# A change to a kernel

A Trainium2 kernel in raw Bass. Each change is traced through the code before it is run; then its result is given, and at the end why.

## The inputs

From the reference program:

~~~python
kernel_name = 'mk_lm_tower_d1_tok_ids1024_r4_e821d6'
~~~

The reference program's inputs, by name, type and shape:

~~~text
x: int32 [8, 512]
L0_tok_codebook: float32 [2048, 256]
L0_tok_W1: float32 [256, 1024]
L0_tok_b1: float32 [1024]
L0_tok_W2: float32 [1024, 256]
L0_tok_b2: float32 [256]
L0_attn_Wq: float32 [128, 1024]
L0_attn_Wk: float32 [128, 256]
L0_attn_Wv: float32 [128, 256]
L0_attn_Wo: float32 [1024, 256]
L0_attn_q_phase_angle: float32 [16]
L0_attn_alibi_log_slopes: float32 [16]
L0_ffn_U1: float32 [256, 64]
L0_ffn_V1: float32 [64, 1024]
L0_ffn_b1: float32 [1024]
L0_ffn_U2: float32 [1024, 64]
L0_ffn_V2: float32 [64, 256]
L0_ffn_b2: float32 [256]
~~~

## The kernel

This version passes the check below. Parts that the changes do not touch are left out, as marked.

~~~python
import concourse.bass as bass
from concourse import mybir
from contextlib import ExitStack
F32 = mybir.dt.float32
F32R = mybir.dt.float32r
I32 = mybir.dt.int32
U32 = mybir.dt.uint32
ALU = mybir.AluOpType
ACT = mybir.ActivationFunctionType
P = 128
ROWS, DIM, HID = 2048, 256, 1024
B, T = 8, 512
NT = T // P
HEADS, D, KVH = 16, 64, 4
REP = HEADS // KVH
PAIRS = HEADS // 2
RANK, FF = 64, 1024
KD = DIM // P
KH = HID // P
KF = FF // P
EPS = 1e-5
TRI = T * (NT + 1) // 2
ROW = DIM + P + KVH * D
MASKED = 1e30
LEAST_SLOPE = 1e-10
Q_AT = {3: 0, 0: 512, 2: 640, 1: 1024}
P_AT = {3: 0, 0: 513, 2: 642, 1: 1027}
K_AT = {0: 0, 1: 512, 3: 896, 2: 1024}
Q_ORDER = (3, 2, 0, 1)
SUM_AT = {q: n for n, q in enumerate(Q_ORDER)}
UNITS = ((3,), (2, 0), (1,))
UNIT_AT = {3: 0, 2: 0, 0: 384, 1: 0}
UNIT_DONE = (2, 6, 8)
PAIR_ORDER = [(q, e, u) for u in range(len(UNITS)) for e in range(2) for q in UNITS[u]]
PAIR_NO = {(q, e): n for n, (q, e, u) in enumerate(PAIR_ORDER)}
def lm_tower(nc, x, codebook, W1, b1, W2, b2, Wq, Wk, Wv, Wo, angle, log_slope, U1, V1, c1, U2, V2, c2, out):
    table = nc.dram_tensor("token_table", (ROWS, ROW), F32, kind="Internal").ap()
    early_rows = nc.dram_tensor("early_rows", (ROWS, DIM + P), F32, kind="Internal").ap()
    early_values = nc.dram_tensor("early_values", (ROWS, KVH * D), F32, kind="Internal").ap()
    with ExitStack() as ctx:
        def sem(name):
            return ctx.enter_context(nc.semaphore(name))
        def sb(name, shape, dt=F32):
            return ctx.enter_context(nc.sbuf_tensor(name, shape, dt))
# ... lines 45 to 68 left out
        ps = ctx.enter_context(nc.psum_tensor("ps", [P, 8 * 512], F32))
        def bank(n):
            return ps[:, n * 512:(n + 1) * 512]
# ... lines 72 to 75 left out
def token_table(nc, part, env):
    g = env
    bank, ident, causal, slope = g["bank"], g["ident"], g["causal"], g["slope"]
    def sem(name):
        return part.enter_context(nc.semaphore(name))
    def sb(name, shape, dt=F32):
        return part.enter_context(nc.sbuf_tensor(name, shape, dt))
    CH = 512
    NC = ROWS // CH
    STEPS = NC * KH
    BEHIND, HID_RING = 2, 4
# ... lines 87 to 122 left out
    def hid_bank(n):
        return bank(n % 2)
    def ct_bank(k):
        return bank(2 + k)
    def row_bank(t):
        return bank(4 + t)[:, 0:DIM]
    def twice(t, n):
        return t.rearrange("p (n d) -> p n d", n=n).unsqueeze(2).broadcast_to([P, n, 2, D])
    def w1_part(n):
        return n % KD, slice(n // KD * HID // 2, (n // KD + 1) * HID // 2)
# ... lines 133 to 140 left out
    TURN_AT, VALUES_AT = 6, 7
    with nc.Block() as block:
        @block.sync
        def _(sp):
            def load_rows(i):
                if i >= 2:
                    sp.wait_ge(ct_full, KD * (i - 1))
                sp.dma_start(rows[:, i % 2, :, :], g["codebook"][i * CH:(i + 1) * CH, :].rearrange("(t p) n -> p t n", p=P))\
                    .then_inc(rows_in[i % 2], 16)
# ... lines 150 to 178 left out
            def step(ins):
                steps[0] += 1
                ins.then_inc(pool_step, 1)
                pool.wait_ge(pool_step, steps[0])
# ... lines 183 to 216 left out
            def ct_highs(i):
                for k in range(KD):
                    act.wait_ge(ct_full, KD * i + k + 1)
                    if i >= 2:
                        act.wait_ge(hid_full, KH * (i - 1))
                    act.activation(ct_hi[:, i % 2, k, :], ct_bank(k), ACT.Copy).then_inc(ct_high, 1)
            def tok_highs(i):
                act.wait_ge(tok_full, i + 1)
                if i >= 1:
                    act.wait_ge(v_full, 2 * i)
                act.activation(tok_hi, ct_bank(0), ACT.Copy).then_inc(tok_high, 1)
            def keep_values(i):
                if i >= 1:
                    act.wait_ge(g["values_in"], 16 * i)
                    act.wait_ge(g["right_in"], 16 * i)
                for n in range(2):
                    act.wait_ge(v_full, 2 * i + n + 1)
                    act.activation(vals[:, 2 * n:2 * n + 2, :], ct_bank(1 - n).rearrange("p (t c) -> p t c", t=2),
                                   ACT.Copy).then_inc(v_kept, 1)
# ... lines 236 to 274 left out
        def _(dve):
            steps = [0]
            def step(ins):
                steps[0] += 1
                ins.then_inc(v_step, 1)
                dve.wait_ge(v_step, steps[0])
            def ct_lows(i):
                for k in range(KD):
                    dve.wait_ge(ct_high, KD * i + k + 1)
                    dve.tensor_tensor(ct_lo[:, i % 2, k, :], ct_bank(k), ct_hi[:, i % 2, k, :].bitcast(F32), ALU.subtract)\
                        .then_inc(ct_low, 1)
            def keep_rows(i):
                for n in range(2):
# ... lines 288 to 297 left out
                    dve.tensor_tensor(made[:, 2 * n:2 * n + 2, 0:DIM], both,
                                      b2_row[:, :].unsqueeze(1).broadcast_to([P, 2, DIM]), ALU.add).then_inc(row_kept, 1)
            def norm_front(i):
                dve.wait_ge(row_kept, 2 * i + 2)
                if i >= 1:
                    dve.wait_ge(guess_done, i)
                for t in range(NT):
                    ins = dve.bn_stats(row_stats[:, t, :], made[:, t, 0:DIM])
                step(ins)
                for t in range(NT):
                    ins = dve.bn_aggr(row_mv[:, t, :], row_stats[:, t, :])
                step(ins)
                dve.tensor_scalar(var[:, :], row_mv[:, :, 1], EPS, None, ALU.add).then_inc(var_done, 1)
            def norm_back(i):
                dve.wait_ge(guess_done, i + 1)
# ... lines 313 to 326 left out
            def tok_lows(i):
                dve.wait_ge(tok_high, i + 1)
                dve.tensor_tensor(tok_lo, ct_bank(0), tok_hi.bitcast(F32), ALU.subtract).then_inc(tok_low, 1)
# ... lines 330 to 343 left out
            for n in range(STEPS):
# ... lines 345 to 365 left out
                if n in halves:
# ... lines 367 to 369 left out
                    if n == 6:
                        low.then_inc(wv_low, 1)
                if n == 13:
                    dve.wait_ge(trig_out, 3)
# ... lines 374 to 402 left out
        def _(pe):
            def turn_rows(i):
                pe.wait_ge(rows_in[i % 2], 16 * (i // 2 + 1))
                if i >= 1:
                    pe.wait_ge(ct_low, KD * i)
                if i >= 3:
                    pe.wait_ge(v_kept, 2 * (i - 2))
                for k in range(KD):
                    for t in range(NT):
                        mm = pe.transpose(ct_bank(k)[:, t * P:(t + 1) * P], rows[:, i % 2, t, k * P:(k + 1) * P], ident[:, :])
                    mm.then_inc(ct_full, 1)
            def first_product(n):
# ... lines 415 to 420 left out
                for k in range(KD):
                    if n == 0 or n == KH // 2:
                        pe.wait_ge(w1_low, n // (KH // 2) * KD + k + 1)
                    pe.matmul(hid_bank(n), w1_hi[:, k, cols], ct_hi[:, i % 2, k, :], start=k == 0, stop=False)
# ... lines 425 to 443 left out
            def turn_tokens(i):
                pe.wait_ge(tok_normed, i + 1)
                pe.wait_ge(ct_low, KD * min(i + 3, NC))
                for t in range(NT):
                    mm = pe.transpose(ct_bank(0)[:, t * P:(t + 1) * P], tokens[t], ident[:, :])
                mm.then_inc(tok_full, 1)
            def make_values(i):
                pe.wait_ge(tok_low, i + 1)
                pe.wait_ge(wv_low, 1)
                for t in range(NT):
                    dst = ct_bank(1 - t // 2)[:, t % 2 * DIM:(t % 2 + 1) * DIM]
                    at = slice(t * P, (t + 1) * P)
                    pe.matmul(dst, tok_hi[:, at], wv_hi, start=True, stop=False)
                    pe.matmul(dst, tok_lo[:, at], wv_hi, start=False, stop=False)
                    mm = pe.matmul(dst, tok_hi[:, at], wv_lo, start=False, stop=True)
                    if t % 2 == 1:
                        mm.then_inc(v_full, 1)
# ... lines 461 to 468 left out
                    second_product(n - BEHIND)
                if KH <= n < STEPS and n % KH == TURN_AT:
                    turn_tokens(n // KH - 1)
                if KH <= n < STEPS and n % KH == VALUES_AT:
                    make_values(n // KH - 1)
            for n in range(30):
                pe.matmul(hid_bank(1), w1_hi[:, 0, 0:P], w1_hi[:, 0, 0:CH], start=True, stop=True)
ALL = B * HEADS
O_RING = 10
FF_RING = 4
ALL_PAIRS = ALL // 2
P_RING = 4
SLOTS = ALL_PAIRS + 2
def early(t):
    i, j = divmod(t, PAIRS)
    out = []
    if t + 1 < ALL_PAIRS:
        out.append(("q", t + 1, 0))
    if 1 <= i < B and j in (2, 3):
        out.append(("w", i - 1, 2 * (j - 2)))
    return out
def middle(t):
    i, j = divmod(t, PAIRS)
    return [({5: "y", 6: "u", 7: "d"}[j], i - 1, 0)] if 1 <= i < B and j in (5, 6, 7) else []
def late(t):
    i, j = divmod(t, PAIRS)
    out = []
    if t % 2 == 0 and t // 2 + 1 < ALL // REP:
        out.append(("k", t // 2 + 1, 0))
    if i + 1 < B and j == 3:
        out.append(("x", i + 1, 0))
    if 1 <= i < B:
        b = i - 1
        if j in (2, 3):
            out.append(("w", b, 2 * (j - 2) + 1))
        if j == 5:
            out.append(("y", b, 1))
        if j == 6:
            out += [("f", b, m) for m in range(4)]
            for m in (4, 6):
                out += [("g", b, m - 4), ("g", b, m - 3), ("f", b, m), ("f", b, m + 1)]
            out += [("g", b, m) for m in range(4, KF)]
        if j == 7:
            out.append(("d", b, 1))
    return out
def burst(t):
    return ("f", t // PAIRS - 1, 0) in late(t)
def layer(nc, part, env):
    g = env
    ident, causal, slope, bank, idx = g["ident"], g["causal"], g["slope"], g["bank"], g["idx"]
    def sem(name):
        return part.enter_context(nc.semaphore(name))
    def sb(name, shape, dt=F32):
        return part.enter_context(nc.sbuf_tensor(name, shape, dt))
# ... lines 523 to 542 left out
    turn_ps = g["ps"][:, 2 * 512:2 * 512 + TRI]
    o_bank, a_bank, c_bank = bank(5), bank(6), bank(7)
    y_bank = (c_bank, a_bank)
    rows_in, stored = sem("rows_in"), sem("stored")
    first_rows_in, first_values_in = sem("first_rows_in"), sem("first_values_in")
# ... lines 548 to 559 left out
    o_high, o_low = sem("o_high"), sem("o_low")
    w_full, h_added = sem("w_full"), sem("h_added")
    u_full, u_high, u_low = sem("u_full"), sem("u_high"), sem("u_low")
    ff_full, ff_made, ff_used = sem("ff_full"), sem("ff_made"), sem("ff_used")
    z_high, z_low = sem("z_high"), sem("z_low")
    d_full, d_added = sem("d_full"), sem("d_added")
    end_var, end_guess, end_xn = sem("end_var"), sem("end_guess"), sem("end_xn")
    end_y_full, end_y_high, end_y_low = sem("end_y_full"), sem("end_y_high"), sem("end_y_low")
    end_u_full, end_u_high, end_u_low = sem("end_u_full"), sem("end_u_high"), sem("end_u_low")
    end_f_full, end_f_made, end_g_full = sem("end_f_full"), sem("end_f_made"), sem("end_g_full")
    end_z_high, end_z_low, end_d_full, end_d_added = (sem("end_z_high"), sem("end_z_low"), sem("end_d_full"),
                                                      sem("end_d_added"))
    opening = [("x", 0, 0), ("k", 0, 0), ("q", 0, 0)]
    home = {("x", 0, 0): c_bank, ("q", 0, 0): bank(4)}
    every = [("k", 0, 0)] + [use for t in range(SLOTS) for use in early(t) + middle(t) + late(t)]
    def bank_of(kind, n, m):
        if (kind, n, m) in home:
            return home[kind, n, m]
        if kind in "qx" or (kind, m) in (("y", 1), ("f", 2), ("f", 6)) or kind == "k" and n % 2 == 0:
            return a_bank
        return c_bank
    before = {}
    for shared in (a_bank, c_bank):
        uses = [use for use in every if bank_of(*use) is shared and (use[0] not in "fg" or use[0] == "f" and use[2] in (2, 6)
                                                                    or use[0] == "g" and use[2] == 0)]
        before.update(zip(uses[1:], uses))
    emptied = {"q": lambda p, m: (q_low, p + 1), "k": lambda c, m: (k_low, c + 1),
               "x": lambda b, m: (x_low, b + 1),
               "w": lambda b, t: (h_added, NT * b + t + 1),
               "y": lambda b, k: (y_low, KD * b + k + 1), "u": lambda b, m: (u_low, b + 1),
               "f": lambda b, m: (ff_made, KF * b + m + 1),
               "g": lambda b, m: (z_low, b + 1), "d": lambda b, n: (d_added, 2 * b + n + 1)}
    def f_bank(n, m):
        return (bank(0), bank(1), a_bank, o_bank)[m % 4]
    def last_w(m):
        return bank(m)
    HALF = T // 2
    end_y = [g["ps"][:, a * 512:(a + 2) * 512].rearrange("p (k n) -> p k n", k=KD)[:, :, 0:HALF] for a in (6, 2)]
    end_u = [bank(4)[:, 0:HALF], bank(5)[:, 0:HALF]]
# ... lines 599 to 602 left out
    def cols(half):
        return slice(half * HALF, (half + 1) * HALF)
    def tiles(half):
        return slice(2 * half, 2 * half + 2)
    def end_ff(n):
        return ff[:, n % FF_RING, n // FF_RING % 2 * HALF:(n // FF_RING % 2 + 1) * HALF]
# ... lines 609 to 611 left out
    def value_bank(n):
        return bank(3 - n)
    with nc.Block() as block:
        @block.sync
        def _(sp):
# ... lines 617 to 621 left out
            for b in range(B - 1):
                sp.wait_ge(d_added, 2 * b + 2)
                sp.dma_start(g["out"][b:b + 1, :, :].rearrange("a (t p) n -> p (a t) n", p=P), h[:, b % 3, :, :])\
                    .then_inc(stored, 16)
# ... lines 626 to 632 left out
            def gather(b):
                if b >= 3:
                    pool.wait_ge(stored, 16 * (b - 2))
                if b == 1:
                    pool.wait_ge(g["left_in"], 16 * ROWS // T)
                    pool.wait_ge(g["right_in"], 16 * ROWS // T)
                for t in range(NT):
                    pool.indirect_dma_start(out=token_rows[:, b % 3, t, :], out_offset=None, in_=g["table"],
                                            in_offset=bass.IndirectOffsetOnAxis(ap=idx[:, b, t:t + 1].bitcast(U32), axis=0),
                                            bounds_check=ROWS - 1).then_inc(rows_in, 16)
            def root(name):
                pool.wait_ge(var_done, norm_no[name])
                pool.tensor_tensor(guess[:, :], var[:, :], minus_half[:, :], ALU.pow).then_inc(guess_done, 1)
            def normalize(t, u):
                pool.wait_ge(recip_done, len(UNITS) * t + u + 1)
                q = UNITS[u][0]
                for e in range(2):
                    s = 2 * t + e
                    at = probs[:, s % P_RING, P_AT[q]:P_AT[q] + P * (q + 1)]
                    ins = pool.tensor_scalar(at, at, recip[:, t % 2, e, SUM_AT[q]:SUM_AT[q] + 1], None, ALU.mult)
                    if u == len(UNITS) - 1:
                        ins.then_inc(normed, 1)
            def gather_first(columns, src, signal):
                for t in range(NT):
                    pool.indirect_dma_start(out=token_rows[:, 0, t, columns], out_offset=None, in_=src,
                                            in_offset=bass.IndirectOffsetOnAxis(ap=idx[:, 0, t:t + 1].bitcast(U32), axis=0),
                                            bounds_check=ROWS - 1).then_inc(signal, 16)
# ... lines 660 to 683 left out
        def _(act):
            def exps(t, u, heads=(0, 1)):
                for q, e, of in PAIR_ORDER:
                    if of == u and e in heads:
                        act.wait_ge(biased, 2 * NT * t + PAIR_NO[q, e] + 1)
                        ring, end = (2 * t + e) % P_RING, P_AT[q] + P * (q + 1)
                        at, least = probs[:, ring, P_AT[q]:end + 1], probs[:, ring, end:end + 1]
                        act.activation(at, at, ACT.Exp, bias=least, scale=-1.0,
                                       accum_out=sums[:, t % 2, e, SUM_AT[q]:SUM_AT[q] + 1]).then_inc(exped, 1)
            def move(s):
                act.wait_ge(turned, s + 1)
                if s >= 2:
                    act.wait_ge(valued, s - 1)
                act.activation(turned_sb[:, s % 2, :], turn_ps, ACT.Copy).then_inc(moved, 1)
            def high(kind, n, m):
                if kind == "q":
                    act.wait_ge(q_full, n + 1)
                    if n >= 2:
                        act.wait_ge(scored, len(UNITS) * (n - 1))
                    act.activation(q_hi[:, n % 2, :], bank_of("q", n, 0), ACT.Copy).then_inc(q_high, 1)
                if kind == "k":
                    act.wait_ge(k_full, n + 1)
                    if n >= 2:
                        act.wait_ge(scored, len(UNITS) * REP // 2 * (n - 1))
                    act.activation(k_hi[:, n % 2, :], bank_of("k", n, 0), ACT.Copy).then_inc(k_high, 1)
                if kind == "x":
                    act.wait_ge(x_full, n + 1)
                    act.activation(pos_hi[:, n % 2, :], bank_of("x", n, m), ACT.Copy).then_inc(x_high, 1)
                if kind == "y":
                    act.wait_ge(y_full, KD * n + m + 1)
                    if m == 0 and n >= 1:
                        act.wait_ge(d_full, 2 * n)
                    act.activation(y_hi[:, m, :], y_bank[m], ACT.Copy).then_inc(y_high, 1)
                if kind == "u":
                    act.wait_ge(u_full, n + 1)
                    act.activation(rank_both[:, :], c_bank, ACT.Copy).then_inc(u_high, 1)
                if kind == "f":
                    e = KF * n + m
                    act.wait_ge(ff_full, e + 1)
                    if e >= FF_RING:
                        act.wait_ge(ff_used, e - FF_RING + 1)
                    act.activation(ff[:, e % FF_RING, :], f_bank(n, m), ACT.Gelu_apprx_tanh, bias=g["c1_col"][:, m:m + 1])\
                        .then_inc(ff_made, 1)
                if kind == "g" and m == KF - 1:
                    act.wait_ge(ff_used, KF * (n + 1))
                    act.activation(z_hi, c_bank, ACT.Copy).then_inc(z_high, 1)
            def o_part(p):
                act.wait_ge(valued, 2 * p + 2)
                if p >= O_RING:
                    act.wait_ge(w_full, NT * ((p - O_RING) // PAIRS + 1))
                act.activation(o_hi[:, p % O_RING, :], o_bank, ACT.Copy).then_inc(o_high, 1)
            act.activation(spare[:, :], ident[:, 0:1], ACT.Exp)
# ... lines 736 to 738 left out
                act.wait_ge(last_full, n + 1)
                act.activation(vals[:, 2 * n:2 * n + 2, :], value_bank(n).rearrange("p (t c) -> p t c", t=2), ACT.Copy)\
                    .then_inc(last_kept, 1)
            for use in opening:
                high(*use)
            for t in range(SLOTS):
                if t < ALL_PAIRS:
                    exps(t, 0, (0,))
                if t >= 2:
                    move(2 * (t - 2) + 1)
                if t < ALL_PAIRS:
                    exps(t, 0, (1,))
                if t == ALL_PAIRS:
                    act.activation(spare[:, :], ident[:, 0:1], ACT.Gelu_apprx_tanh)
                for use in early(t):
                    high(*use)
                if t < ALL_PAIRS:
                    exps(t, 1)
                for use in middle(t):
                    high(*use)
                if t >= 2:
                    o_part(t - 2)
                if 1 <= t <= ALL_PAIRS:
                    move(2 * (t - 1))
                if t < ALL_PAIRS:
                    exps(t, 2)
                for use in late(t):
                    high(*use)
                    if use[0] == "f" and use[2] == KF - 1:
                        act.activation(spare[:, :], ident[:, 0:1], ACT.Exp)
            def y_part(half):
                act.wait_ge(end_y_full, half + 1)
                act.activation(y_hi[:, :, cols(half)], end_y[half], ACT.Copy).then_inc(end_y_high, 1)
            def u_part(half):
                act.wait_ge(end_u_full, half + 1)
                act.activation(rank_both[:, cols(half)], end_u[half], ACT.Copy).then_inc(end_u_high, 1)
            def gelus(half, first_m, end_m):
                for m in range(first_m, end_m):
                    n = KF * half + m
                    act.wait_ge(end_f_full, n + 1)
                    if n >= 2 * FF_RING:
                        act.wait_ge(end_g_full, (n - 2 * FF_RING) // 2 + 1)
                    act.activation(end_ff(n), end_f[n % 4], ACT.Gelu_apprx_tanh, bias=g["c1_col"][:, m:m + 1])\
                        .then_inc(end_f_made, 1)
            def z_part(half):
                act.wait_ge(end_g_full, KF // 2 * (half + 1))
                act.activation(z_hi[:, cols(half)], end_z_ps[half], ACT.Copy).then_inc(end_z_high, 1)
# ... lines 786 to 796 left out
        def _(dve):
            done = [0]
            def step(ins):
                done[0] += 1
                ins.then_inc(v_step, 1)
            def stepped():
                dve.wait_ge(v_step, done[0])
            def norm_front(name):
                stepped()
                for t in range(NT):
                    ins = dve.bn_aggr(mv[:, t, :], stats[:, t, :])
                step(ins)
                stepped()
                dve.tensor_scalar(var[:, :], mv[:, :, 1], EPS, None, ALU.add).then_inc(var_done, 1)
            def norm_root(name):
                dve.wait_ge(guess_done, norm_no[name])
                step(dve.tensor_tensor(tmp[:, :], guess[:, :], guess[:, :], ALU.mult))
                stepped()
                step(dve.tensor_tensor(tmp[:, :], tmp[:, :], var[:, :], ALU.mult))
                stepped()
                step(dve.tensor_scalar(tmp[:, :], tmp[:, :], -0.5, 1.5, ALU.mult, ALU.add))
                stepped()
                step(dve.tensor_tensor(guess[:, :], guess[:, :], tmp[:, :], ALU.mult))
            def norm_back(name):
                src = h[:, name[1] % 3, :, :]
                stepped()
                if name[1] >= 1:
                    dve.wait_ge(y_full, KD * name[1])
                for t in range(NT):
                    ins = dve.tensor_scalar(xn[:, t, :], src[:, t, :], mv[:, t, 0:1], guess[:, t:t + 1],
                                            ALU.subtract, ALU.mult)
                ins.then_inc(xn_done, 1)
            def minima(t, u):
                dve.wait_ge(scored, len(UNITS) * t + u + 1)
                for q, e, of in PAIR_ORDER:
                    if of == u:
                        s = 2 * t + e
                        if u == 0 and s >= P_RING:
                            dve.wait_ge(turned, s - P_RING + 1)
                        at = slice(Q_AT[q], Q_AT[q] + P * (q + 1))
                        start, end = P_AT[q], P_AT[q] + P * (q + 1)
                        dve.tensor_tensor_reduce(out=probs[:, s % P_RING, start:end],
                                                 in0=bank(e)[:, UNIT_AT[q]:UNIT_AT[q] + P * (q + 1)],
                                                 in1=causal[:, at], scale=slope[:, s % HEADS:s % HEADS + 1], scalar=3e38,
                                                 op0=ALU.add, op1=ALU.min,
                                                 accum_out=probs[:, s % P_RING, end:end + 1]).then_inc(biased, 1)
            def invert(t, u):
                dve.wait_ge(exped, 2 * NT * t + UNIT_DONE[u])
                of = slice(SUM_AT[UNITS[u][0]], SUM_AT[UNITS[u][-1]] + 1)
                dve.reciprocal(recip[:, t % 2, :, of], sums[:, t % 2, :, of]).then_inc(recip_done, 1)
            def after_minima(kind, n, m):
                return kind in "gyd" or kind == "k" and bank_of("k", n, m) is c_bank
            def normalize_first(t):
                dve.wait_ge(recip_done, len(UNITS) * t + 2)
                for e in range(2):
                    at = probs[:, (2 * t + e) % P_RING, P_AT[0]:P_AT[0] + P]
                    ins = dve.tensor_scalar(at, at, recip[:, t % 2, e, SUM_AT[0]:SUM_AT[0] + 1], None, ALU.mult)
                ins.then_inc(first_normed, 1)
            def low(kind, n, m):
                if kind == "q":
                    dve.wait_ge(q_high, n + 1)
                    dve.tensor_tensor(q_lo[:, n % 2, :], bank_of("q", n, 0), q_hi[:, n % 2, :].bitcast(F32), ALU.subtract)\
                        .then_inc(q_low, 1)
                if kind == "k":
                    dve.wait_ge(k_high, n + 1)
                    dve.tensor_tensor(k_lo[:, n % 2, :], bank_of("k", n, 0), k_hi[:, n % 2, :].bitcast(F32), ALU.subtract)\
                        .then_inc(k_low, 1)
                if kind == "x":
                    dve.wait_ge(x_high, n + 1)
                    dve.tensor_tensor(pos_lo[:, n % 2, :], bank_of("x", n, m), pos_hi[:, n % 2, :].bitcast(F32), ALU.subtract)\
                        .then_inc(x_low, 1)
                if kind == "w":
                    dve.wait_ge(w_full, NT * n + m + 1)
                    dve.tensor_tensor(h[:, n % 3, m, :], c_bank[:, 0:DIM], h[:, n % 3, m, :], ALU.add).then_inc(h_added, 1)
                    dve.wait_ge(h_added, NT * n + m + 1)
                    step(dve.bn_stats(stats[:, m, :], h[:, n % 3, m, :]))
                if kind == "y":
                    dve.wait_ge(y_high, KD * n + m + 1)
                    dve.tensor_tensor(y_lo[:, m, :], y_bank[m], y_hi[:, m, :].bitcast(F32), ALU.subtract).then_inc(y_low, 1)
                if kind == "u":
                    dve.wait_ge(u_high, n + 1)
                    dve.tensor_tensor(rank_both[D:P, :], c_bank[D:P, :], rank_both[D:P, :].bitcast(F32), ALU.subtract)\
                        .then_inc(u_low, 1)
                if kind == "g" and m == KF - 1:
                    dve.wait_ge(z_high, n + 1)
                    dve.tensor_tensor(z_lo, c_bank, z_hi.bitcast(F32), ALU.subtract).then_inc(z_low, 1)
                if kind == "d":
                    dve.wait_ge(c2_added, n + 1)
                    dve.wait_ge(d_full, 2 * n + m + 1)
                    two = h[:, n % 3, 2 * m:2 * m + 2, :]
                    dve.tensor_tensor(two, c_bank.rearrange("p (t n) -> p t n", t=2), two, ALU.add).then_inc(d_added, 1)
            def o_rest(p):
                dve.wait_ge(o_high, p + 1)
                dve.tensor_tensor(o_lo[:, p % O_RING, :], o_bank, o_hi[:, p % O_RING, :].bitcast(F32), ALU.subtract)\
                    .then_inc(o_low, 1)
            dve.wait_ge(tok_high, 1)
            dve.tensor_tensor(tok_lo, bank(2), tok_hi.bitcast(F32), ALU.subtract).then_inc(tok_low, 1)
            for use in opening:
                low(*use)
            for t in range(SLOTS):
                i, j = divmod(t, PAIRS)
                if t < ALL_PAIRS:
                    minima(t, 0)
                if 1 <= t <= ALL_PAIRS:
                    invert(t - 1, 2)
                for use in late(t - 1) if t >= 1 else []:
                    if after_minima(*use):
                        low(*use)
                if 1 <= i < B and j == 4:
                    norm_front(("y", i - 1))
                if 1 <= i < B and j == 5:
                    norm_back(("y", i - 1))
                for use in early(t):
                    if use[0] == "w":
                        low(*use)
                if t < ALL_PAIRS:
                    minima(t, 1)
                    invert(t, 0)
                for use in early(t):
                    if use[0] != "w":
                        low(*use)
                if t < ALL_PAIRS:
                    minima(t, 2)
                    invert(t, 1)
                    normalize_first(t)
                for use in middle(t):
                    low(*use)
                if t >= 2:
                    o_rest(t - 2)
                for use in late(t):
                    if not after_minima(*use):
                        low(*use)
                if 1 <= i < B and j == 4:
                    norm_root(("y", i - 1))
            def add_part(half):
                dve.wait_ge(w_full, NT * (B - 1) + 2 * half + 2)
                two = last_h[:, tiles(half), :]
                dve.tensor_tensor(two, last_w(half).rearrange("p (t n) -> p t n", t=2), two, ALU.add).then_inc(h_added, 2)
            def end_stats(half):
                dve.wait_ge(h_added, NT * (B - 1) + 2 * half + 2)
                for t in (2 * half, 2 * half + 1):
                    ins = dve.bn_stats(stats[:, t, :], last_h[:, t, :])
                step(ins)
            def end_variance(half):
                stepped()
                for t in (2 * half, 2 * half + 1):
                    ins = dve.bn_aggr(mv[:, t, :], stats[:, t, :])
                step(ins)
                stepped()
                dve.tensor_scalar(var[:, tiles(half)], mv[:, tiles(half), 1], EPS, None, ALU.add).then_inc(end_var, 1)
            def end_root(half):
                of = lambda t: t[:, tiles(half)]
                dve.wait_ge(end_guess, half + 1)
                step(dve.tensor_tensor(of(tmp), of(guess), of(guess), ALU.mult))
                stepped()
                step(dve.tensor_tensor(of(tmp), of(tmp), of(var), ALU.mult))
                stepped()
                step(dve.tensor_scalar(of(tmp), of(tmp), -0.5, 1.5, ALU.mult, ALU.add))
                stepped()
                step(dve.tensor_tensor(of(guess), of(guess), of(tmp), ALU.mult))
            def end_normed(half):
                stepped()
                for t in (2 * half, 2 * half + 1):
                    ins = dve.tensor_scalar(xn[:, t, :], last_h[:, t, :], mv[:, t, 0:1], guess[:, t:t + 1],
                                            ALU.subtract, ALU.mult)
                ins.then_inc(end_xn, 1)
            def y_rest(half):
                dve.wait_ge(end_y_high, half + 1)
                dve.tensor_tensor(y_lo[:, :, cols(half)], end_y[half], y_hi[:, :, cols(half)].bitcast(F32), ALU.subtract)\
                    .then_inc(end_y_low, 1)
            def u_rest(half):
                dve.wait_ge(end_u_high, half + 1)
                dve.tensor_tensor(rank_both[D:P, cols(half)], end_u[half][D:P, :], rank_both[D:P, cols(half)].bitcast(F32),
                                  ALU.subtract).then_inc(end_u_low, 1)
            def add_c2(half):
                dve.wait_ge(end_xn, half + 1)
                step(dve.tensor_tensor(last_h[:, tiles(half), :], last_h[:, tiles(half), :],
                                       g["c2_row"][:, :].unsqueeze(1).broadcast_to([P, 2, DIM]), ALU.add))
            def z_rest(half):
                dve.wait_ge(end_z_high, half + 1)
                dve.tensor_tensor(z_lo[:, cols(half)], end_z_ps[half], z_hi[:, cols(half)].bitcast(F32), ALU.subtract)\
                    .then_inc(end_z_low, 1)
            def add_d(half):
                stepped()
                dve.wait_ge(end_d_full, half + 1)
                two = last_h[:, tiles(half), :]
                dve.tensor_tensor(two, end_d[half].rearrange("p (t n) -> p t n", t=2), two, ALU.add)\
                    .then_inc(end_d_added, 1)
            add_part(0)
# ... lines 986 to 1006 left out
        def _(pe):
            def opened(use):
                if use in before:
                    kind, n, m = before[use]
                    over, count = emptied[kind](n, m)
                    pe.wait_ge(over, count)
            def three(dst, pairs, low_of_x=None):
                parts = [x for (wh, wl), (xh, xl) in pairs for x in ((wh, xh), (wl, xh), (wh, xl))]
                for n, (w, x) in enumerate(parts):
                    if low_of_x and n == len(parts) - 1:
                        pe.wait_ge(*low_of_x)
                    mm = pe.matmul(dst, w, x, start=n == 0, stop=n == len(parts) - 1)
                return mm
            def both(w, n):
                return w[:, n, :, :].rearrange("p a d -> p (a d)")
            def turn_rows(dst, src):
                for t in range(NT):
                    mm = pe.transpose(dst[:, t * P:(t + 1) * P], src[:, t, :], ident[:, :])
                return mm
            def last_products(t, pairs):
                tok = slice(t * P, (t + 1) * P)
                dst = last_w(t // 2)[:, (t % 2) * DIM:(t % 2 + 1) * DIM]
                for e in pairs:
                    slot = (PAIRS * (B - 1) + e) % O_RING
                    pe.matmul(dst, o_hi[:, slot, tok], g["wo_hi"][:, e, :], start=e == 0 and t % 2 == 0, stop=False,
                              skip_group_check=True)
                    pe.matmul(dst, o_lo[:, slot, tok], g["wo_hi"][:, e, :], start=False, stop=False, skip_group_check=True)
                    mm = pe.matmul(dst, o_hi[:, slot, tok], g["wo_lo"][:, e, :], start=False, stop=e == PAIRS - 1,
                                   skip_group_check=True)
                return mm
            def last_ahead(t, pairs=range(PAIRS - 2)):
                if t % 2 == 0 and pairs[0] == 0:
                    pe.wait_ge(biased, 2 * NT * ALL_PAIRS)
                pe.wait_ge(o_low, PAIRS * B - 2)
                last_products(t, pairs)
            def last_two(half):
                pe.wait_ge(o_low, PAIRS * B)
                last_products(2 * half, range(PAIRS - 2, PAIRS))
                last_products(2 * half + 1, range(PAIRS - 2, PAIRS)).then_inc(w_full, 2)
            def y_turned(half):
                pe.wait_ge(end_xn, half + 1)
                if half == 0:
                    pe.wait_ge(d_added, 2 * (B - 1))
                else:
                    pe.wait_ge(moved, ALL)
                for k in range(KD):
                    for t in range(2):
                        mm = pe.transpose(end_y[half][:, k, t * P:(t + 1) * P], xn[:, 2 * half + t, k * P:(k + 1) * P],
                                          ident[:, :])
                mm.then_inc(end_y_full, 1)
            def u_made(half):
                pe.wait_ge(end_y_low, half + 1)
                if half == 0:
                    pe.wait_ge(moved, ALL)
                else:
                    pe.wait_ge(o_low, PAIRS * B)
                at = cols(half)
                three(end_u[half], [((both(g["u1_hi"], k), both(g["u1_lo"], k)), (y_hi[:, k, at], y_lo[:, k, at]))
                                    for k in range(KD)]).then_inc(end_u_full, 1)
            def f_made(half, first_m, end_m):
                pe.wait_ge(end_u_low, half + 1)
                for m in range(first_m, end_m):
                    n = KF * half + m
                    if n == 0 or n == 3:
                        pe.wait_ge(h_added, NT * (B - 1) + (2 if n == 0 else 4))
                    if n >= 4:
                        pe.wait_ge(end_f_made, n - 3)
                    of_m = slice(m * P, (m + 1) * P)
                    pe.matmul(end_f[n % 4], g["v1_hi"][:, of_m], rank_both[:, cols(half)], start=True, stop=False)
                    pe.matmul(end_f[n % 4], g["v1_lo"][:, of_m], rank_both[:, cols(half)], start=False, stop=True)\
                        .then_inc(end_f_full, 1)
            def g_made(half, first_m, end_m):
                for m in range(first_m, end_m):
                    n = KF * half + m
                    if m % 2 == 0:
                        pe.wait_ge(end_f_made, n + 2)
                    to = slice(m % 2 * D, (m % 2 + 1) * D)
                    mm = pe.matmul(end_z_ps[half][to, :], g["u2"][:, m, :], end_ff(n), start=m < 2, stop=m >= KF - 2,
                                   skip_group_check=True, tile_position=(0, m % 2 * D))
                    if m % 2 == 1:
                        mm.then_inc(end_g_full, 1)
            def d_made(half):
                pe.wait_ge(end_z_low, half + 1)
                for t in range(2):
                    at = slice((2 * half + t) * P, (2 * half + t + 1) * P)
                    mm = three(end_d[half][:, t * DIM:(t + 1) * DIM],
                               [((z_hi[:, at], z_lo[:, at]), (g["v2_hi"][:, :], g["v2_lo"][:, :]))])
                mm.then_inc(end_d_full, 1)
            def filler(dst, count):
                for n in range(count):
                    pe.matmul(dst, g["v1_hi"][:, 0:P], g["v1_hi"][:, 0:T], start=True, stop=True)
            def product(kind, n, m):
                if kind == "f" and m < 2:
                    pe.wait_ge(biased, 2 * NT * (PAIRS * (n + 1) + 7))
                elif kind == "f" and m == 3:
                    pe.wait_ge(o_low, PAIRS * (n + 1) + 5)
                elif kind == "f" and m in (4, 5, 7):
                    pe.wait_ge(ff_made, KF * n + m - 3)
                elif kind != "g" or m == 0:
                    opened((kind, n, m))
                if kind == "q":
                    cols = slice(2 * n % HEADS * D, (2 * n % HEADS + 2) * D)
                    b = n // PAIRS
                    pe.wait_ge(x_high, b + 1)
                    three(bank_of("q", n, 0), [((g["wq_hi"][:, cols], g["wq_lo"][:, cols]), (pos_hi[:, b % 2, :], pos_lo[:, b % 2, :]))],
                          (x_low, b + 1))\
                        .then_inc(q_full, 1)
                if kind == "k":
                    b, c = divmod(n, KVH)
                    pe.wait_ge(x_high, b + 1)
                    three(bank_of("k", n, 0), [((both(g["wk_hi"], c), both(g["wk_lo"], c)), (pos_hi[:, b % 2, :], pos_lo[:, b % 2, :]))],
                          (x_low, b + 1))\
                        .then_inc(k_full, 1)
                if kind == "x":
                    if n == 0:
                        pe.wait_ge(first_rows_in, 16 * NT)
                    else:
                        pe.wait_ge(rows_in, 16 * NT * n)
                    turn_rows(bank_of("x", n, m), pos[:, n % 3, :, :]).then_inc(x_full, 1)
                if kind == "w":
                    pe.wait_ge(o_low, PAIRS * (n + 1))
                    tok = slice(m * P, (m + 1) * P)
                    three(c_bank[:, 0:DIM],
                          [((o_hi[:, (PAIRS * n + e) % O_RING, tok], o_lo[:, (PAIRS * n + e) % O_RING, tok]),
                            (g["wo_hi"][:, e, :], g["wo_lo"][:, e, :])) for e in range(PAIRS)]).then_inc(w_full, 1)
                if kind == "y":
                    pe.wait_ge(xn_done, norm_no["y", n])
                    turn_rows(y_bank[m], xn[:, :, m * P:(m + 1) * P]).then_inc(y_full, 1)
                if kind == "u":
                    pe.wait_ge(y_low, KD * (n + 1))
                    three(c_bank, [((both(g["u1_hi"], k), both(g["u1_lo"], k)), (y_hi[:, k, :], y_lo[:, k, :]))
                                   for k in range(KD)]).then_inc(u_full, 1)
                if kind == "f":
                    pe.wait_ge(u_low, n + 1)
                    cols = slice(m * P, (m + 1) * P)
                    dst = f_bank(n, m)
                    pe.matmul(dst, g["v1_hi"][:, cols], rank_both[:, :], start=True, stop=False)
                    pe.matmul(dst, g["v1_lo"][:, cols], rank_both[:, :], start=False, stop=True).then_inc(ff_full, 1)
                if kind == "g":
                    e = KF * n + m
                    pe.wait_ge(ff_made, e + 1)
                    half = slice(m % 2 * D, (m % 2 + 1) * D)
                    pe.matmul(c_bank[half, :], g["u2"][:, m, :], ff[:, e % FF_RING, :], start=m < 2, stop=m >= KF - 2,
                              skip_group_check=True, tile_position=(0, m % 2 * D)).then_inc(ff_used, 1)
                if kind == "d":
                    pe.wait_ge(z_low, n + 1)
                    for t in (2 * m, 2 * m + 1):
                        tok = slice(t * P, (t + 1) * P)
                        mm = three(c_bank[:, (t % 2) * DIM:(t % 2 + 1) * DIM],
                                   [((z_hi[:, tok], z_lo[:, tok]), (g["v2_hi"][:, :], g["v2_lo"][:, :]))])
                    mm.then_inc(d_full, 1)
            def scores(t, u):
                if u == 0:
                    pe.wait_ge(q_low, t + 1)
                    pe.wait_ge(k_low, t // 2 + 1)
                    if t >= 1:
                        pe.wait_ge(biased, 2 * NT * t)
                    if t >= 1 and burst(t - 1):
                        pe.wait_ge(ff_made, KF * (t // PAIRS - 1) + 6)
                else:
                    pe.wait_ge(biased, 2 * NT * t + UNIT_DONE[u - 1])
                slot = t // 2 % 2
                for q in UNITS[u]:
                    for n, (w, x) in enumerate(((q_hi, k_hi), (q_lo, k_hi), (q_hi, k_lo))):
                        for e in range(2):
                            rows = slice(e * D, (e + 1) * D)
                            mm = pe.matmul(bank(e)[:, UNIT_AT[q]:UNIT_AT[q] + P * (q + 1)], w[rows, t % 2, q * P:(q + 1) * P],
                                           x[rows, slot, 0:P * (q + 1)], start=n == 0, stop=n == 2, tile_position=(e * D, 0))
                mm.then_inc(scored, 1)
            def turn(s):
                pe.wait_ge(normed, s + 1)
                pe.wait_ge(first_normed, s // 2 + 1)
                if s >= 1:
                    pe.wait_ge(moved, s)
                else:
                    pe.wait_ge(last_kept, 2)
                for k in range(NT):
                    for q in range(k, NT):
                        mm = pe.transpose(turn_ps[:, K_AT[k] + P * (q - k):K_AT[k] + P * (q - k + 1)],
                                          probs[:, s % P_RING, P_AT[q] + P * k:P_AT[q] + P * (k + 1)], ident[:, :])
                mm.then_inc(turned, 1)
            def values(s, tiles):
# ... lines 1189 to 1198 left out
                for k in tiles:
                    for e in range(2):
                        rows = slice(e * D, (e + 1) * D)
                        mm = pe.matmul(o_bank[rows, P * k:T], v_rows[:, b % 3, k, n // REP * D:(n // REP + 1) * D],
                                       turned_sb[:, (s + e) % 2, K_AT[k]:K_AT[k] + T - P * k],
                                       start=k == 0, stop=k == NT - 1, skip_group_check=True, tile_position=(0, e * D))
# ... lines 1205 to 1253 left out
            last_two(1)
            pe.wait_ge(moved, ALL)
            filler(bank(4), 4)
            y_turned(0)
# ... lines 1258 to 1276 left out
_INS = ["x", "L0_tok_codebook", "L0_tok_W1", "L0_tok_b1", "L0_tok_W2", "L0_tok_b2", "L0_attn_Wq", "L0_attn_Wk",
        "L0_attn_Wv", "L0_attn_Wo", "L0_attn_q_phase_angle", "L0_attn_alibi_log_slopes", "L0_ffn_U1", "L0_ffn_V1",
        "L0_ffn_b1", "L0_ffn_U2", "L0_ffn_V2", "L0_ffn_b2"]
_OUT = ((B, T, DIM), "float32")
def kernel(**inputs):
# ... lines 1282 to 1287 left out
    for name in _INS:
        a = _np.ascontiguousarray(inputs[name])
        arrays[f"in_{name}_dram"] = a
        args.append(nc.dram_tensor(f"in_{name}_dram", a.shape, _mybir.dt.from_np(a.dtype), kind="ExternalInput").ap())
    shape, dtype = _OUT
    args.append(nc.dram_tensor("out_dram", shape, _mybir.dt.from_np(_np.dtype(dtype)), kind="ExternalOutput").ap())
# ... lines 1294 to 1297 left out
~~~

## The check

Each version is built for the chip and then run in the instruction-level simulator with its race detector on. The run must end, and the outputs must be finite and agree with the reference within bounds. A version can fail by a data race, a semaphore race, a deadlock, NaN or inf, wrong values, a read of memory that it has not written, or a refusal by the build. The simulator fills memory that was never written with NaN and refuses most reads of bytes that still belong to an earlier tile.

## Change 1, to the kernel above

~~~diff
--- before.py
+++ after.py
@@ -484,6 +484,8 @@
     out = []
     if t + 1 < ALL_PAIRS:
         out.append(("q", t + 1, 0))
+        if j == PAIRS - 1:
+            out.append(("k", (t + 1) // 2, 0))
     if 1 <= i < B and j in (2, 3):
         out.append(("w", i - 1, 2 * (j - 2)))
     return out
@@ -493,7 +495,7 @@
 def late(t):
     i, j = divmod(t, PAIRS)
     out = []
-    if t % 2 == 0 and t // 2 + 1 < ALL // REP:
+    if t % 2 == 0 and j != PAIRS - 2:
         out.append(("k", t // 2 + 1, 0))
     if i + 1 < B and j == 3:
         out.append(("x", i + 1, 0))
@@ -575,9 +577,11 @@
     def bank_of(kind, n, m):
         if (kind, n, m) in home:
             return home[kind, n, m]
-        if kind in "qx" or (kind, m) in (("y", 1), ("f", 2), ("f", 6)) or kind == "k" and n % 2 == 0:
-            return a_bank
-        return c_bank
+        if kind == "q":
+            return c_bank if n % PAIRS in (1, 7) else a_bank
+        if kind == "k":
+            return a_bank if n == 0 or n % KVH == 2 else c_bank
+        return a_bank if kind == "x" or (kind, m) in (("y", 1), ("f", 2), ("f", 6), ("d", 1)) else c_bank
     before = {}
     for shared in (a_bank, c_bank):
         uses = [use for use in every if bank_of(*use) is shared and (use[0] not in "fg" or use[0] == "f" and use[2] in (2, 6)
@@ -754,14 +758,14 @@
                     high(*use)
                 if t < ALL_PAIRS:
                     exps(t, 1)
+                if 1 <= t <= ALL_PAIRS:
+                    move(2 * (t - 1))
                 for use in middle(t):
                     high(*use)
+                if t < ALL_PAIRS:
+                    exps(t, 2)
                 if t >= 2:
                     o_part(t - 2)
-                if 1 <= t <= ALL_PAIRS:
-                    move(2 * (t - 1))
-                if t < ALL_PAIRS:
-                    exps(t, 2)
                 for use in late(t):
                     high(*use)
                     if use[0] == "f" and use[2] == KF - 1:
@@ -884,7 +888,8 @@
                     dve.wait_ge(c2_added, n + 1)
                     dve.wait_ge(d_full, 2 * n + m + 1)
                     two = h[:, n % 3, 2 * m:2 * m + 2, :]
-                    dve.tensor_tensor(two, c_bank.rearrange("p (t n) -> p t n", t=2), two, ALU.add).then_inc(d_added, 1)
+                    dve.tensor_tensor(two, bank_of(kind, n, m).rearrange("p (t n) -> p t n", t=2), two, ALU.add)\
+                        .then_inc(d_added, 1)
             def o_rest(p):
                 dve.wait_ge(o_high, p + 1)
                 dve.tensor_tensor(o_lo[:, p % O_RING, :], o_bank, o_hi[:, p % O_RING, :].bitcast(F32), ALU.subtract)\
@@ -917,10 +922,15 @@
                         low(*use)
                 if t < ALL_PAIRS:
                     minima(t, 2)
+                for use in middle(t):
+                    if use[0] != "y":
+                        low(*use)
+                if t < ALL_PAIRS:
                     invert(t, 1)
                     normalize_first(t)
                 for use in middle(t):
-                    low(*use)
+                    if use[0] == "y":
+                        low(*use)
                 if t >= 2:
                     o_rest(t - 2)
                 for use in late(t):
@@ -1152,7 +1162,7 @@
                     pe.wait_ge(z_low, n + 1)
                     for t in (2 * m, 2 * m + 1):
                         tok = slice(t * P, (t + 1) * P)
-                        mm = three(c_bank[:, (t % 2) * DIM:(t % 2 + 1) * DIM],
+                        mm = three(bank_of(kind, n, m)[:, (t % 2) * DIM:(t % 2 + 1) * DIM],
                                    [((z_hi[:, tok], z_lo[:, tok]), (g["v2_hi"][:, :], g["v2_lo"][:, :]))])
                     mm.then_inc(d_full, 1)
             def scores(t, u):
~~~

### Trace

1. The hunks in order.
 - `early(t)` gains `("k", (t + 1) // 2, 0)` at j = 7.
 - `late(t)` drops the guard `t // 2 + 1 < ALL // REP` and tests `j != PAIRS - 2` instead.
 - `bank_of` spreads q, k and d over `a_bank` (PSUM bank 6) and `c_bank` (bank 7). This also feeds `before`.
 - The ACT slot loop issues `move(2 * (t - 1))` before `middle` and `exps(t, 2)` before `o_part`.
 - The DVE low of `d` reads `bank_of(kind, n, m)`.
 - The DVE slot loop takes the u and d lows of `middle` before `invert(t, 1)`, and the y low after `normalize_first`.
 - The PE product of `d` writes `bank_of(kind, n, m)`.

2. The constants. B = 8, HEADS = 16, KVH = 4 and REP = 4. So ALL = 128, PAIRS = 8, ALL_PAIRS = 64, SLOTS = 66 and ALL // REP = 32. Valid k products are n = 0..31, four per batch, and valid x products are n = 0..7.

3. Which k uses now arise at the start? The opening gives k 0. `late(0)` gives k 1, `late(2)` gives k 2 and `late(4)` gives k 3. `late(6)` has j = 6 and gives none, while `early(7)` gives (7 + 1) // 2 = 4. Slot 8 then gives k 5. The sequence has no gap or repeat, and k 4 arrives in slot 7, before `scores(8, 0)` waits for `k_low` >= 5.

4. Does k 4 at `early(7)` have its operand? It needs `x_high` >= 2. x 1 is listed in `late(3)`, so it is earlier. The ring slot 4 % 2 = 0 last held k 2, used by slots 4 and 5. `high` waits for `scored` >= 3 * 2 * 3 = 18, which is all three units of slots 0..5. That is met before slot 7, so the overwrite is ordered.

5. Bank moves, middle batch. q n is in `c_bank` for n % 8 in (1, 7), issued in slots with j = 0 and j = 6. k with n % 4 == 2 is in `a_bank`, issued at j = 2; the others are in `c_bank`. In slot 7 the `c_bank` list runs k (early), then d 0 (middle), while `a_bank` gets q (early), then d 1 (late). `before` is built from `every` with the same `bank_of`, and `opened` waits for the emptied counter of the previous use, for instance (d_added, 2 * b + 1) after d 0. ACT and DVE both pick q and k banks through `bank_of`, and d's writer and its reader were changed together. The d 1 view, two 256-column halves, fills 512 columns of bank 6, so it fits. The suspicion of a half-moved d bank closes here.

6. Could the DVE order stall on the emptied waits? The k 4 low is in the `early` group, after `minima(t, 1)` and `invert(t, 0)`, before d 0's low. d 1's low is in `late(t - 1)` after `minima(t, 0)` of the next slot, as `after_minima` still lists d. q 9 in slot 8 needs only `d_added` for d 0, issued in slot 7. q 10 in slot 9 follows d 1 on `a_bank`, whose low is early in slot 8. These waits point backward.

7. ACT reorder. `move(2 * (t - 1))` waits for `turned` >= 2t - 1. That needs `normed` for slot t - 1, hence `recip_done` from `invert(t - 1, 2)`, which DVE issues after `minima(t, 0)`, and `first_normed` >= t from slot t - 1. Neither depends on `exps(t, 2)`. The PE order of turn against scores is in left-out lines (1205 to 1253), so nothing more is claimed. The DVE u and d lows before `invert(t, 1)` wait for `u_high`, `c2_added` and `d_full`. `u_high` comes from ACT after `move(2 * (t - 1))`, which as above does not need `invert(t, 1)`.

8. The end of the sequence, where the guard was removed. `late(60)`: j = 4, k 31, the last valid one. `late(62)`: j = 6, none. `early(63)`: t + 1 = 64 is not below 64, so none. But the loops run to t = 65. `late(64)`: divmod(64, 8) = (8, 0), `t % 2 == 0`, `j != 6`, so it appends ("k", 33, 0). `late(65)` is odd. The old guard stopped this, since 33 < 32 is false.

9. Does any consumer filter it? The ACT loop is `for t in range(SLOTS)`, with `for use in late(t): high(*use)` under no condition. At t = 64 it emits `high("k", 33, 0)`, whose first line is `act.wait_ge(k_full, n + 1)`, that is `k_full` >= 34.

10. Who can raise `k_full` to 34? Only `product` of kind k, by one each. Uses 0..31 give 32; k 32 is never listed; k 33 itself would give 33 at most. So the count stays at 33 or below whatever the left-out PE loop does. If PE does emit `product("k", 33, 0)`, then b = 33 // 4 = 8 and it waits for `x_high` >= 9. Only x 0..7 exist, because of `i + 1 < B`, so `x_high` ends at 8 and PE blocks as well.

11. DVE agrees with this. `bank_of("k", 33, 0)` has 33 % 4 = 1, so it is `c_bank`, and `after_minima` is true. At t = 65 DVE emits the low of k 33, waiting for `k_high` >= 34. ACT would have to pass its own wait first, so DVE waits too.

12. Would the build stop it earlier? The indices wrap: `k_hi[:, 33 % 2, :]`, `pos_hi[:, 8 % 2, :]` and weight group 33 % 4 = 1. All are in range, and `before` holds the key since `every` comes from the same functions. The operands are legal, so no refusal follows from printed lines.

13. Ranking. Bank assignments, the k ring and the reordered moves show no unordered access in the printed lines. The stray k 33 is certain on every schedule: ACT stops after slot 64's `move`, before `move` of slot 65 and the end parts, so `moved` never reaches ALL and PE's final `pe.wait_ge(moved, ALL)` is also unmet. The forecast is a run that never ends.

Verdict before the run: it deadlocks (chance of passing: 3 in 100).

### Result

The version deadlocked.

~~~text
DeadlockException: Deadlock detected!
simulate(): machine quiescent with 44 timeline(s) still parked — deadlock:
  core 0 I-12993: parked on SemWait { wait: SyncWait { sync_type: semaphore, id: 166, ant_name: Some("x_high"), wait_mode: sem_ge_imm, wait_value: Some(9), wait_reg: None }, receive_overhead_ns: 29 }
  core 0 I-13012: 
~~~

## Trying a fix

Steps 8 to 10 found it: `late(64)` appends ("k", 33, 0). The message's `x_high` wait for 9 is `b + 1` with b = 33 // 4 = 8, while only x 0..7 exist. The message is cut after I-13012. `late` needs its upper bound back beside the new test.

~~~diff
--- before.py
+++ after.py
@@ -496,5 +496,5 @@
     i, j = divmod(t, PAIRS)
     out = []
-    if t % 2 == 0 and j != PAIRS - 2:
+    if t % 2 == 0 and j != PAIRS - 2 and t // 2 + 1 < ALL // REP:
         out.append(("k", t // 2 + 1, 0))
     if i + 1 < B and j == 3:
~~~

With the bound, `late` gives k up to 31 at t = 60 and nothing at t = 64, so all 32 k products have operands and every listed x exists. `early` is already bounded by `t + 1 < ALL_PAIRS`. The remaining risk is a second fault behind the first: the DVE low of d 0 now waits for `c2_added` before `invert(t, 1)`, and the Pool and PE slot orders are in left-out lines. That leaves a moderate doubt. Chance of passing: 80 in 100.

The patched version passed the check.

The pass confirms that the restored bound lets the run end and that the reordered lows, moves and bank changes hold together in the simulator; the patched version was not run on a chip. No run tested those hunks alone. The patch cures the fault and gives up no part of the change, since the only k use it removes is one past the last batch. No other printed place needs mending.

## Why change 1 failed

The deciding rule is arithmetic in the code: a wait for a count that the instructions in the program cannot supply never ends, and the eight `x` uses, x 0 to x 7, raise `x_high` once each, so nothing supplies a ninth increment. Before the change, `t // 2 + 1 < ALL // REP` protected these lines, since 33 < 32 is false. A chip would hang too (not run); the Trainium skill's page "Debugging Trainium Hangs" lists unsatisfiable semaphore waits as a cause.

The trace in hindsight. The forecast was right, by the real cause. Steps 8 to 10 decided it. Step 6 is false in "q 9 in slot 8 needs only `d_added` for d 0, issued in slot 7": d is first listed at t = 15, so q 9 follows k 4 on `c_bank`. Its "q 10 in slot 9 follows d 1 on `a_bank`" is false too: q 10 follows q 8. The pairs meant are q 17 after d 0 and q 18 after d 1. Step 5's "In slot 7" with d 0 has the same slip; the first such slot is 15. Step 7 left the PE order open in unprinted lines; the patched version's pass supports it under the simulator.

To carry over. When a bound in a work-list function is replaced by a phase test, evaluate the function at every drain slot past the last real item, here t = 64 and 65, and compare each wait it creates with the total increments available.
